# A change to a kernel

A Trainium2 kernel in raw Bass. Each change is traced through the code before it is run; then its result is given, and at the end why.

## The inputs

From the reference program:

~~~python
kernel_name = 'mk_recurrent_d1_jaxref_r4_a24a5a'
_drawn_inputs = setup_inputs
def setup_inputs(seed: int=0):
    np.random.seed(seed)
    _w = jnp.asarray
    def _L0_attn_setup():
        import jax, jax.numpy as jnp
        import numpy as np
        B, S, D, H = (4, 1024, 256, 16)
        DH = D // H
        key = jax.random.key(seed)
        ks = jax.random.split(key, 6)
        std = 0.02
        return {'hidden_states': jax.random.normal(ks[0], (B, S, D), jnp.float32), 'Wq': jax.random.normal(ks[1], (D, D), jnp.float32) * std, 'bq': jnp.zeros((D,), jnp.float32), 'Wqa': jax.random.normal(ks[2], (D, H), jnp.float32) * std, 'bqa': jnp.zeros((H,), jnp.float32), 'Wk': jax.random.normal(ks[3], (D, D), jnp.float32) * std, 'bk': jnp.zeros((D,), jnp.float32), 'Wka': jax.random.normal(ks[4], (D, H), jnp.float32) * std, 'bka': jnp.zeros((H,), jnp.float32), 'Wt': jax.random.normal(ks[5], (D, D), jnp.float32) * std, 'bt': jnp.zeros((D,), jnp.float32)}
    _L0_attn_in = _L0_attn_setup()
    def _L0_ffn_setup():
        import jax, jax.numpy as jnp
        import numpy as np
        B, S, H, F, E, K = (2, 256, 256, 512, 8, 2)
        key = jax.random.key(seed)
        ks = jax.random.split(key, 5)
        scale_h = 1.0 / np.sqrt(H)
        scale_f = 1.0 / np.sqrt(F)
        return {'inputs': jax.random.normal(ks[0], (B, S, H), dtype=jnp.float32), 'router_w': jax.random.normal(ks[1], (H, E), dtype=jnp.float32) * scale_h, 'w1': jax.random.normal(ks[2], (E, H, F), dtype=jnp.float32) * scale_h, 'w3': jax.random.normal(ks[3], (E, H, F), dtype=jnp.float32) * scale_h, 'w2': jax.random.normal(ks[4], (E, F, H), dtype=jnp.float32) * scale_f}
    _L0_ffn_in = _L0_ffn_setup()
    _d = {'L0_attn_hidden_states': _L0_attn_in['hidden_states'], 'L0_attn_Wq': _L0_attn_in['Wq'], 'L0_attn_bq': _L0_attn_in['bq'], 'L0_attn_Wqa': _L0_attn_in['Wqa'], 'L0_attn_bqa': _L0_attn_in['bqa'], 'L0_attn_Wk': _L0_attn_in['Wk'], 'L0_attn_bk': _L0_attn_in['bk'], 'L0_attn_Wka': _L0_attn_in['Wka'], 'L0_attn_bka': _L0_attn_in['bka'], 'L0_attn_Wt': _L0_attn_in['Wt'], 'L0_attn_bt': _L0_attn_in['bt'], 'L0_ffn_router_w': _L0_ffn_in['router_w'], 'L0_ffn_w1': _L0_ffn_in['w1'], 'L0_ffn_w3': _L0_ffn_in['w3'], 'L0_ffn_w2': _L0_ffn_in['w2']}
    _x0 = _d['L0_attn_hidden_states']
    _d['L0_attn_hidden_states'] = jax.random.normal(jax.random.fold_in(jax.random.key(seed), 1), (8, 1024, 256), dtype=_x0.dtype)
    del _x0
    return _d
def setup_inputs(seed=0):
    import zlib
    import numpy as np
    out = dict(_drawn_inputs(seed))
    spreads = {'L0_attn_bq': (0.0, 0.362),
     'L0_attn_bqa': (0.0, 0.8),
     'L0_attn_bk': (0.0, 0.8),
     'L0_attn_bka': (0.0, 0.8),
     'L0_attn_bt': (0.0, 0.357)}
    factors = {'L0_attn_Wqa': 64.0, 'L0_attn_Wk': 24.831, 'L0_attn_Wka': 8.0, 'L0_attn_Wt': 8.0}
    for name, (base, spread) in spreads.items():
        noise = np.random.default_rng([zlib.crc32(name.encode()), seed]).standard_normal(out[name].shape)
        drawn = base * np.exp(spread * noise) if base else spread * noise
        out[name] = jnp.asarray(drawn.astype(out[name].dtype))
    for name, factor in factors.items():
        out[name] = (out[name] * factor).astype(out[name].dtype)
    return out
~~~

## The kernel

This version passes the check below. Parts that the changes do not touch are left out, as marked.

~~~python
import concourse.bass as bass
from concourse import mybir
from contextlib import ExitStack
def recurrent_attention_moe(
    nc: bass.Bass,
    x_in: bass.AP,
    Wq_in: bass.AP,
    bq_in: bass.AP,
    Wqa_in: bass.AP,
    bqa_in: bass.AP,
    Wk_in: bass.AP,
    bk_in: bass.AP,
# ... lines 13 to 21 left out
):
# ... lines 23 to 31 left out
    P = 128
    B, S, D = x_in.shape
# ... lines 34 to 36 left out
    T = B * S
    NT = T // P
    KC = D // P
    FC = F // P
    BT = 4
    NB = NT // BT
    GB = 4
    NG = B // GB
    BPG = NB // NG
# ... lines 46 to 51 left out
    NR = 2 * NG
    BPR = NB // NR
    NTR = NT // NR
# ... lines 55 to 59 left out
    assert CH == FC * D and NS % 2 == 1 and E == BPG
# ... lines 61 to 67 left out
    assert TY == TPB == 2 * TQ
    SHARES = ((3, 3), (3, 3), (3, 3), (3, 3))
    SPLITS, at = [], 0
    for shares in SHARES:
        SPLITS.append([range(at, at + shares[0]), range(at + shares[0], at + sum(shares))])
        at += sum(shares)
    assert at == NCH
    x_t = x_in.rearrange("b s d -> (b s) d").rearrange("(n p) d -> p n d", p=P)
    out_t = out.rearrange("b s d -> (b s) d").rearrange("(n p) d -> p n d", p=P)
# ... lines 77 to 82 stand in the diff
    xs_t = xs_dram.rearrange("(n p) d -> p n d", p=P)
    ctx = ExitStack()
    with ctx:
        def sb(name, shape, dt):
            return ctx.enter_context(nc.sbuf_tensor(name, shape, dt))
        def sem(name):
            return ctx.enter_context(nc.semaphore(name))
        WR = sb("weights", [P, (NCH + 1) * 2 * CH], fp16)
        XX = sb("xn_both_ways", [P, 2 * BPG * BT * D], fp32)
        RA = sb("work", [P, RAW], fp32)
        AT = sb("attention_work", [P, 6 * D], fp32)
        Wq = sb("Wq", [P, KC, D], fp32)
        Wk = sb("Wk", [P, KC, D], fp32)
        WqT = sb("WqT", [P, KC, D], fp32)
# ... lines 97 to 99 left out
        before = sb("before", [P, P], bf16)
# ... lines 101 to 106 left out
        bcol = sb("bcol", [P, 2, KC], fp32)
        sbias = sb("sbias", [P, 2], fp32)
        pooled = sb("pooled", [P, 2, KC, B], fp32)
# ... lines 110 to 122 left out
        def view(region, at, shape, dt=fp32):
            n = 1
            for s in shape:
                n *= s
            size = {fp16: 2, bf16: 2}.get(dt, 4)
            v = region[:, at:at + n * size // 4]
            if dt != fp32:
                v = v.bitcast(dt)
            if len(shape) == 1:
                return v
            names = "abcd"[:len(shape)]
            kw = {c: s for c, s in zip(names[1:], shape[1:])}
            return v.rearrange("p (" + " ".join(names) + ") -> p " + " ".join(names), **kw)
        def weight_view(chunk):
            return WR[:, (chunk + 1) * 2 * CH:(chunk + 2) * 2 * CH].bitcast(fp32)
        XN = view(XX, 0, [BPG * BT, D])
        XNf = view(XX, 0, [BPG * BT * D])
        XT = view(XX, BPG * BT * D, [BPG * BT * KC * P])
        itemp = view(XX, BPG * BT * D, [NS], i32)
        XTt = view(XX, BPG * BT * D, [BPG * BT, D])
        XT4 = view(XX, BPG * BT * D, [BPG * BT, KC, P])
# ... lines 144 to 150 left out
        assert S == CH == 4 * D
# ... lines 152 to 155 left out
        IN_BLOCKS = NR - 2
        at_routing = [AT if part == IN_BLOCKS else RA[:, 2 * BW:4 * BW] for part in range(NR)]
# ... lines 158 to 163 left out
        assert 6 * NTR <= EJ and 9 * EJ + 3 * NS <= 2 * BW and 9 * EJ <= 6 * D and 2 * EJ <= 512
# ... lines 165 to 168 left out
        assert o + 2 * BW + 64 <= RAW
        GX = [[view(XX, (2 * q + s) * D, [2, KC, P], fp16) for s in range(SUB)] for q in range(2)]
        GXf = [view(XX, 2 * q * D, [SUB, 2 * D], fp16) for q in range(2)]
        XG = [view(XX, 4 * D + q * 2 * TS, [2, KC, TS], fp16) for q in range(2)]
        o = 4 * D + 4 * TS
        assert SUB == 2
        SG = view(XX, o, [FC, TS])
        HH = [view(XX, o + (1 + q) * FC * TS, [2, FC, TS], fp16) for q in range(2)]
        oy = o + 3 * FC * TS
        YB = [view(XX, oy + q * SUB * D, [SUB, D]) for q in range(2)]
        ot = oy + 2 * SUB * D
        YG = [[view(XX, (2 * q + c) * D, [D]) for c in range(2)] for q in range(TY)]
        assert 2 * TY * D <= ot
        XR = [view(XX, ot + q * D, [D]) for q in range(TQ)]
        OB = [view(XX, ot + (4 + q) * D, [D]) for q in range(TQ)]
        SF = [view(XX, ot + (8 + q) * D, [D]) for q in range(TQ)]
        XC = [view(XX, ot + (12 + q) * D, [KC, P]) for q in range(TQ)]
        of = ot + 16 * D
        assert of >= BPG * BT * D
        BE = view(XX, of, [B, D])
# ... lines 189 to 196 stand in the diff
        assert TQ * D <= 2 * BW
        PS = ctx.enter_context(nc.psum_tensor("PS", [P, 8, 512], fp32))
        psT = [PS[:, 2 * q:2 * q + 2, :].rearrange("p b (u t) -> p (b u) t", t=P) for q in range(2)]
        psTf = [PS[:, 2 * q:2 * q + 2, :].rearrange("p b n -> p (b n)") for q in range(2)]
        psS = PS[:, 4:6, :]
        psX = PS[:, 7, :]
        logits_at = 7 * 512 - (NR - 1) * NTR * E
        assert logits_at >= 6 * 512
        psL = PS[:, :, :].rearrange("p b n -> p (b n)")[:, logits_at:logits_at + NT * E].rearrange(
            "p (n e) -> p n e", e=E)
        bank = [5 if part == IN_BLOCKS else 2 for part in range(NR)]
        psRank = [PS[:, n, 0:EJ] for n in bank]
        psCnt = [PS[:, n, EJ:2 * EJ] for n in bank]
        psGU = [PS[:, f, :].rearrange("p (m t) -> p m t", m=2) for f in range(FC)]
        psXG = PS[:, 4:6, :].bitcast(fp16).rearrange("p b (c t) -> p b c t", t=TS)
        psY = PS[:, 6:8, :].rearrange("p b (s d) -> p b s d", d=D)
# ... lines 213 to 219 stand in the diff
        s_dc = sem("vector_chain")
        s_ac = sem("scalar_chain")
        s_turn = sem("pool_turn")
        s_vturn = sem("vector_turn")
        s_x = [sem(f"x_loaded{q}") for q in range(2)]
        s_var = sem("variance_ready")
        s_std = sem("std_ready")
# ... lines 227 to 249 left out
        s_pooled = sem("pooled_ready")
# ... lines 251 to 271 left out
        s_hh = sem("hidden_hi_ready")
        s_hl = sem("hidden_lo_ready")
        s_y = sem("expert_out_done")
        s_yb = sem("expert_out_copied")
        s_yst = sem("expert_out_stored")
        s_yfree = sem("expert_out_free")
        s_wtp = sem("out_weights_scaled")
        s_eff = sem("out_weights_folded")
# ... lines 280 to 286 stand in the diff
        s_xtst = sem("xnT_stored")
        s_s = sem("attention_out_done")
        s_f = sem("ffn_out_ready")
        s_sf = sem("gate_ready")
        s_o = sem("out_ready")
        s_ost = [sem(f"out_stored{q}") for q in range(TQ)]
        s_ofree = sem("out_free")
        block = ctx.enter_context(nc.Block())
        class Chain:
# ... lines 296 to 303 left out
            def leave(self, turns):
                assert self.n - self.at == self.steps, (self.n - self.at, self.steps)
                self.n, self.off = self.at + self.steps * turns, None
        @block.sync
        def _(sp):
            def load_constants():
                for dst, src in ((Wq, Wq_in), (Wk, Wk_in)):
                    sp.dma_start(dst[:, :, :], src.rearrange("(c p) n -> p c n", p=P)).then_inc(s_cl, 16)
                sp.dma_start(rw[:, :, :], router_in.rearrange("(c p) n -> p c n", p=P)).then_inc(s_cl, 16)
                for m, src in enumerate((bq_in, bk_in)):
                    for c in range(KC):
                        sp.dma_start(bcol[:, m, c:c + 1], src[c * P:(c + 1) * P].rearrange("(p a) -> p a", a=1)
                                     ).then_inc(s_cl, 16)
                sp.wait_ge(s_cm, 1)
                for dst, src in ((Wqa, Wqa_in), (Wka, Wka_in)):
                    sp.dma_start(dst[:, :, 0:H], src.rearrange("(c p) n -> p c n", p=P)).then_inc(s_cl, 16)
                for m, src in enumerate((bqa_in, bka_in)):
                    for b in range(GB):
                        sp.dma_start(sbias[HP * b:HP * b + H, m:m + 1],
                                     src.rearrange("(n a) -> n a", a=1)).then_inc(s_cl, 16)
# ... lines 324 to 346 left out
            def load_halves(i, q, first=False):
                if not first:
                    sp.wait_ge(s_sct[q], i * (2 * BT * 16))
                sp.dma_start(SC[q], rows(xs_t, i * 2 + q)).then_inc(s_scl[q], 16)
# ... lines 351 to 359 left out
            for q in range(2):
                load_halves(0, q, True)
            store_transposes(0)
            with sp.Fori(0, BPG // 2 - 2) as i:
                for q in range(2):
                    load_halves(i + 1, q)
# ... lines 366 to 370 left out
            for i in range(BPG // 2):
                for q in range(2):
                    store_block(i, 1, q, i * 2 + q + 3 < BPG)
                    if i == 0:
                        load_halves(BPG // 2 - 1, q)
                if i == BPG // 2 - 2:
                    for q in range(2):
                        load_halves(BPG // 2, q)
            store_transposes(1)
# ... lines 380 to 385 stand in the diff
                if e == E:
                    sp.wait_ge(s_zero, 16 * E)
# ... lines 388 to 401 stand in the diff
            for q in range(2):
                sp.wait_ge(s_sct[q], NB // 2 * (2 * BT * 16))
            def row_of(t):
                src = rowoff[0:1, t:t + 1] if isinstance(t, int) else rowoff[0:1, ds(t, 1)]
                return sp.value_load(src, min_val=0, max_val=E * RG - TS)
            def load_tile(t, q, first=False):
                row = row_of(t)
                if not first:
                    sp.wait_ge(s_xgt, t - 1)
                sp.dma_start(GXf[q], sorted_dram[ds(row, TS), :].rearrange("(s p) d -> p s d", p=P)
                             ).then_inc(s_g[q], 16)
            def store_tile(t, q):
                sp.wait_ge(s_yb, t + (1 + CREDIT))
                sp.dma_start(rows(y_t, t, SUB), YB[q]).then_inc(s_yst, 16)
                sp.wait_ge(s_yst, t * 16 + 16)
                sp.sem_inc(s_yfree, 1)
# ... lines 418 to 423 stand in the diff
                    store_tile(i * 2 + q, q)
            for t in range(NS - 3, NS):
                store_tile(t, t % 2)
            def load_tail(j, q):
                at = slice(j, j + 1) if isinstance(j, int) else ds(j, 1)
                sp.dma_start(XR[q], x_t[:, at, :]).then_inc(s_tx[q], 16)
                sp.dma_start(XC[q], xt_t[:, at, :].rearrange("p a (c t) -> p (a c) t", c=KC)).then_inc(s_tx[q], 16)
            def store_tail(i, q):
# ... lines 432 to 455 left out
        def _(pool):
# ... lines 457 to 501 left out
            for part in range(NR):
                pool.wait_ge(s_slots, part + 1)
                with pool.Fori(0, BPR // 2) as i:
                    for q in range(2):
                        scatter(i + part * (BPR // 2), q)
            pool.wait_ge(s_slots, NR + 1)
# ... lines 508 to 525 left out
        def _(act):
            a = nc.scalar
            ch = Chain(act, s_ac)
            def load_expert(e, q):
                for m, src in enumerate((w1_in, w3_in, w2_in)):
                    of = src[e:e + 1] if isinstance(e, int) else src[ds(e, 1)]
                    of = of.rearrange("a (c p) n -> p (a c) n", p=P)
# ... lines 533 to 535 left out
                    act.dma_start(dst.rearrange("p (c n) -> p c n", c=of.shape[1]), of).then_inc(s_w[q], 16)
            load_expert(0, 0)
            load_expert(1, 1)
            for m, dst in enumerate((WqT, WkT)):
# ... lines 540 to 549 left out
            def attention(n, split, after_probs=lambda: None):
                act.wait_ge(s_A, n + 1)
                a.copy(A.rearrange("p c n -> p (c n)"), psX[:, 0:KC * P]).then_inc(s_Ac, 1)
                for c in split[0]:
                    hi(c)
                act.wait_ge(s_mx, n + 1)
                a.activation(PR, psS.rearrange("p b n -> p (b n)"), ACT.Exp,
                             bias=small[:, 4:5], scale=SCALE, accum_out=small[:, 5:6]).then_inc(s_ex, 1)
                after_probs()
                act.wait_ge(s_pt, n + 1)
                a.copy(PT, psT[0]).then_inc(s_ptc, 1)
                for c in split[1]:
                    hi(c)
                act.wait_ge(s_pxt, n + 1)
                a.copy(pxT.rearrange("p c n -> p (c n)"), psX[:, 256:256 + KC * P]).then_inc(s_pxtc, 1)
# ... lines 565 to 576 left out
            def block_steps(i, grp, q, prefetch=False, first=False, more=True):
# ... lines 578 to 591 left out
                src = XN[:, m * BT:(m + 1) * BT, :] if isinstance(m, int) else XN[:, ds(m * BT, BT), :]
                a.activation(XS[q][:, :, 0, :], src, ACT.Copy, scale=XSC).then_inc(s_hi, 1)
# ... lines 594 to 611 left out
            def choice_weights():
                act.wait_ge(s_choice, NR)
                a.activation(imp[:, 1, :], imp[:, 1, :], ACT.Exp).then_inc(s_choice, 1)
# ... lines 615 to 619 left out
            attention(0, SPLITS[0])
            attention(1, SPLITS[1])
# ... lines 622 to 625 left out
            attention(2, SPLITS[2])
            attention(3, SPLITS[3], choice_weights)
# ... lines 628 to 632 left out
            def silu_hi(t, q):
                for h in range(2):
# ... lines 635 to 637 left out
                    a.activation(SG[:, 2 * h:2 * h + 2, :], PS[:, 2 * h:2 * h + 2, 0:TS], ACT.Silu,
# ... lines 639 to 681 left out
        def _(dve):
            v = nc.vector
            ch = Chain(dve, s_dc)
            wqa4 = Wqa[:, :, :].rearrange("p c (a h) -> p c a h", a=1).broadcast_to([P, KC, GB, HP])
            wka4 = Wka[:, :, :].rearrange("p c (a h) -> p c a h", a=1).broadcast_to([P, KC, GB, HP])
            def lo(c):
                k = 1 if c % 3 == 2 else 0
                for h in range(2):
# ... lines 690 to 693 left out
                    v.scalar_tensor_tensor(WR[:, at + CH:at + CH + CH // 2],
                                           weight_view(c)[:, h * CH // 2:(h + 1) * CH // 2], sc[:, k:k + 1],
                                           WR[:, at:at + CH // 2], ALU.mult, ALU.subtract).then_inc(s_wlo, 1)
            def attention(n, during_scores, during_sums):
                grp, k = n // 2, n % 2
                if not k:
                    v.tensor_copy(WA, wqa4).then_inc(s_wa, 1)
                else:
                    v.tensor_tensor(WA, wka4, pooled[:, 0, :, grp * GB:(grp + 1) * GB].rearrange("p c (b a) -> p c b a", a=1)
                                    .broadcast_to([P, KC, GB, HP]), ALU.mult).then_inc(s_wa, 1)
                dve.wait_ge(s_Ac, n + 1)
                ch(v.tensor_tensor(small[:, 6:7], psX[:, 500:501], sbias[:, k:k + 1], ALU.add))
                during_scores()
                dve.wait_ge(s_sc, n + 1)
                ch(v.reduce_max(small[:, 7:8], psS.rearrange("p b n -> p (b n)"), X))
                ch(v.tensor_tensor(small[:, 7:8], small[:, 7:8], small[:, 6:7], ALU.add))
                ch(v.tensor_tensor(small[:, 6:7], small[:, 6:7], small[:, 7:8], ALU.subtract))
                v.tensor_scalar(small[:, 4:5], small[:, 6:7], SCALE, None, ALU.mult).then_inc(s_mx, 1)
                dve.wait_ge(s_ex, n + 1)
                ch(v.reciprocal(small[:, 5:6], small[:, 5:6]))
                during_sums()
                dve.wait_ge(s_px, n + 1)
                v.tensor_scalar(pxn, psX[:, 0:D], small[:, 5:6], None, ALU.mult).then_inc(s_pxn, 1)
                dve.wait_ge(s_pv, n + 1)
                pv = psTf[1][:, 0:KC * P].rearrange("p (c b h) -> p c b h", c=KC, b=GB)
                own = A.rearrange("p c (b h) -> p c b h", b=GB)
                for c in range(KC):
                    mask = headmask[:, c, :].rearrange("p (a h) -> p a h", a=1).broadcast_to([P, GB, HP])
                    last = v.tensor_tensor(own[:, c], pv[:, c], mask, ALU.mult)
                ch(last)
                dst = pooled[:, k, :, grp * GB:(grp + 1) * GB]
                ch(v.tensor_reduce(dst, own, X, ALU.add))
                for c in range(KC):
                    last = v.tensor_scalar(dst[:, c, :], dst[:, c, :], bcol[:, k, c:c + 1], None, ALU.add)
                if not k:
                    last.then_inc(s_pooled, 1)
                    dve.wait_ge(s_pooled, n + 1)
                else:
                    ch(last)
                    v.tensor_tensor(dst, dst, pooled[:, 0, :, grp * GB:(grp + 1) * GB], ALU.mult).then_inc(s_pooled, 1)
# ... lines 734 to 736 left out
            def statistics(m, grp, q, nth):
# ... lines 738 to 746 left out
                v.tensor_scalar(small[:, 16 + 8 * q:16 + 8 * q + BT], meanvar[q][:, :, 1], EPS, None,
                                ALU.add).then_inc(s_var, 1)
# ... lines 749 to 752 left out
            def block_steps(i, grp, q, more=True, first=False):
# ... lines 754 to 760 left out
                ch(v.scalar_tensor_tensor(tmp, std, -0.5, std, ALU.mult, ALU.mult))
                ch(v.tensor_tensor(tmp, tmp, var, ALU.mult))
                ch(v.scalar_tensor_tensor(std, tmp, 1.5, std, ALU.add, ALU.mult))
                for u, row in enumerate(rows(m)):
                    last = v.tensor_scalar(row, row, meanvar[q][:, u, 0:1], std[:, u:u + 1],
                                           ALU.subtract, ALU.mult)
# ... lines 767 to 773 left out
                src = XN[:, m * BT:(m + 1) * BT, :] if isinstance(m, int) else XN[:, ds(m * BT, BT), :]
                v.scalar_tensor_tensor(XS[q][:, :, 1, :], src, XSC, XS[q][:, :, 0, :],
                                       ALU.mult, ALU.subtract).then_inc(s_lo, 1)
# ... lines 777 to 801 left out
            v.tensor_scalar(small_i[:, 0:2], small[:, 10:12], -1.0, 409.0, ALU.mult, ALU.add)
            ch(v.tensor_scalar(fe[:, 4:5], small[:, 10:11], -1.0, 259.0, ALU.mult, ALU.add))
# ... lines 804 to 806 left out
            v.tensor_scalar(fe[:, 2:3], fe[:, 0:1], -1.0, 254.0 - XSC_LOG, ALU.mult, ALU.add)
            v.tensor_scalar(fe[:, 3:4], fe[:, 1:2], -1.0, 254.0, ALU.mult, ALU.add)
            ch(v.tensor_scalar(fe[:, 5:6], fe[:, 4:5], -1.0, 254.0, ALU.mult, ALU.add))
            ch(v.tensor_copy(small_i[:, 0:6], fe[:, 0:6]))
            ch(v.tensor_scalar(sc[:, 0:6].bitcast(i32), small_i[:, 0:6], 23, None, ALU.logical_shift_left))
            v.tensor_tensor(sc[:, 6:7], sc[:, 2:3], sc[:, 4:5], ALU.mult)
            v.tensor_tensor(sc[:, 7:8], sc[:, 3:4], sc[:, 5:6], ALU.mult).then_inc(s_scale, 1)
            dve.wait_ge(s_scale, 1)
            def split(chunks):
                for c in chunks:
                    lo(c)
            taken = small[:, 48:56]
            n_t = small[:, 56:64]
            experts = iotaE[:, :].rearrange("p (e a) -> p e a", a=1).broadcast_to([P, E, NTR])
            resets = notfirst[:, :].rearrange("p (a j) -> p a j", a=1).broadcast_to([P, E, NTR])
            def over_e(ap):
                return ap.rearrange("p e j -> p j e")
            def each_e(ap):
                return ap.rearrange("p (a j) -> p a j", a=1).broadcast_to([P, E, NTR])
            def logits(part):
                dve.wait_ge(s_rt, BPG * (part // 2 + 1) if part != IN_BLOCKS else BPR * (part + 1))
                ch(v.tensor_copy(route[part][0][0], psL[:, part * NTR:(part + 1) * NTR, :].rearrange("p j e -> p e j")))
            def choices(part):
                (L, eq, cand, oh1, oh2, cum, cnt), rf, rc, rci, chosen = route[part]
                own = slice(part * NTR, (part + 1) * NTR)
                def choose(top, oh):
                    ch(v.reduce_max(top, over_e(L), X))
                    ch(v.tensor_tensor(eq, L, each_e(top), ALU.is_equal))
                    ch(v.scalar_tensor_tensor(cand, eq, -float(E), experts, ALU.mult, ALU.add))
                    ch(v.tensor_reduce(rc[2], over_e(cand), X, ALU.min))
                    ch(v.tensor_scalar(rc[2], rc[2], float(E), None, ALU.add))
                    ch(v.tensor_tensor(oh, experts, each_e(rc[2]), ALU.is_equal))
                choose(rc[0], oh1)
                ch(v.scalar_tensor_tensor(L, oh1, FAR, L, ALU.mult, ALU.add))
                choose(rc[1], oh2)
                v.tensor_tensor(imp[:, 1, own], rc[1], rc[0], ALU.subtract).then_inc(s_choice, 1)
                v.tensor_tensor(chosen.rearrange("p (e j) -> p e j", e=E), oh1, oh2, ALU.add).then_inc(s_rank, 1)
            def slots(part):
                (L, eq, slot, oh1, oh2, cum, cnt), rf, rc, rci, chosen = route[part]
                own = slice(part * NTR, (part + 1) * NTR)
                dve.wait_ge(s_rank, 2 * part + 2)
                v.tensor_copy(L, resets)
                ch(v.tensor_copy(cnt, psCnt[part].rearrange("p (e j) -> p e j", e=E)))
                ch(v.tensor_tensor_scan(rf[5], rf[0], rf[6], 0.0, ALU.mult, ALU.add))
                ch(v.tensor_copy(n_t, cum[:, :, NTR - 1]))
                ch(v.tensor_tensor(cum, cum, cnt, ALU.subtract))
                ch(v.tensor_tensor(slot, cum, psRank[part].rearrange("p (e j) -> p e j", e=E), ALU.add))
                if not part:
                    ch(v.tensor_scalar(taken, iotaE[:, :], float(RG), None, ALU.mult))
                ch(v.tensor_tensor(slot, slot, taken.rearrange("p (e a) -> p e a", a=1).broadcast_to([P, E, NTR]),
                                   ALU.add))
                for c, oh in enumerate((oh1, oh2)):
                    ch(v.tensor_tensor(eq, oh, slot, ALU.mult))
                    ch(v.tensor_reduce(rc[c], over_e(eq), X, ALU.add))
                    ch(v.tensor_copy(rci[c], rc[c]))
                    last = v.tensor_copy(rowidx[:, own, c], rci[c].bitcast(u32))
                last.then_inc(s_slots, 1)
                ch(v.tensor_tensor(taken, taken, n_t, ALU.add))
            def choice_weights():
                dve.wait_ge(s_choice, NR + 1)
                ch(v.tensor_scalar(imp[:, 0, :], imp[:, 1, :], 1.0, None, ALU.add))
                ch(v.reciprocal(imp[:, 0, :], imp[:, 0, :]))
                ch(v.tensor_tensor(imp[:, 1, :], imp[:, 0, :], imp[:, 1, :], ALU.mult))
            def tables():
                ends = small[:, 32:40]
                shift, steps = small[:, 16:24], small[:, 24:24 + E - 1]
                ones = small[:, 40:48]
                ch(v.scalar_tensor_tensor(n_t, iotaE[:, :], -float(RG), taken, ALU.mult, ALU.add))
                ch(v.tensor_scalar(small_i[:, 0:E], n_t, float(TS - 1), None, ALU.add))
                ch(v.tensor_scalar(small_i[:, 0:E], small_i[:, 0:E], TS.bit_length() - 1, None,
                                   ALU.logical_shift_right))
                ch(v.tensor_copy(n_t, small_i[:, 0:E]))
                ch(v.memset(ones, 1.0))
                ch(v.tensor_tensor_scan(ends, ones, n_t, 0.0, ALU.mult, ALU.add))
                ch(v.tensor_tensor(shift, ends, n_t, ALU.subtract))
                ch(v.tensor_scalar(shift, shift, float(TS), None, ALU.mult))
                ch(v.scalar_tensor_tensor(shift, iotaE[:, :], -float(RG), shift, ALU.mult, ALU.add))
                v.tensor_tensor(steps, shift[:, 1:E], shift[:, 0:E - 1], ALU.subtract)
                v.tensor_copy(zoff[:, 0:E], taken)
                v.tensor_scalar(zoff[:, E:E + 1], n_t[:, E - 1:E], float(TS), float((E - 1) * RG), ALU.mult, ALU.add)
                ch(v.tensor_scalar(tb[2], iotaT[:, :], ends[:, E - 1:E], float(TS), ALU.min, ALU.mult))
                ch(v.tensor_scalar(n_t, n_t, -float(TS), float(RG), ALU.mult, ALU.add))
                ch(v.tensor_scalar(tb[0], iotaT[:, :], ends[:, 0:1], None, ALU.is_ge))
                ch(v.scalar_tensor_tensor(tb[2], tb[0], n_t[:, 0:1], tb[2], ALU.mult, ALU.add))
                for e in range(1, E - 1):
                    ch(v.tensor_scalar(tb[1], iotaT[:, :], ends[:, e:e + 1], None, ALU.is_ge))
                    v.tensor_tensor(tb[0], tb[0], tb[1], ALU.add)
                    ch(v.scalar_tensor_tensor(tb[2], tb[1], n_t[:, e:e + 1], tb[2], ALU.mult, ALU.add))
                v.tensor_scalar(woff[:, :], tb[0], float(3 * 2 * CH), None, ALU.mult)
                v.tensor_copy(rowoff[:, :], tb[2]).then_inc(s_tables, 1)
            dve.wait_ge(s_cl, 16 * LOADS)
            dve.wait_ge(s_cm, 2)
            attention(0, lambda: (logits(0), choices(0), split(SPLITS[0][0])), lambda: (slots(0), split(SPLITS[0][1])))
            attention(1, lambda: (logits(1), choices(1), split(SPLITS[1][0])), lambda: (slots(1), split(SPLITS[1][1])))
# ... lines 901 to 912 stand in the diff
                        last = v.tensor_scalar(WTP[b % 2][:, c, :], Wt[:, c, :], pooled[:, 1, c, b:b + 1], None,
                                               ALU.mult)
# ... lines 915 to 922 stand in the diff
            ch(v.tensor_copy(past, both.bitcast(i32)))
            ch(v.tensor_scalar(of_y, past, shift[:, 0:1], None, ALU.add))
            for e in range(1, E):
                ch(v.tensor_scalar(beyond, past, float(e * RG), steps[:, e - 1:e], ALU.is_ge, ALU.mult))
                ch(v.tensor_tensor(of_y, of_y, beyond, ALU.add))
            ch(v.tensor_copy(past.bitcast(i32), of_y))
            for q in range(2):
                dve.wait_ge(s_sct[q], NB // 2 * (2 * BT * 16))
            v.tensor_copy(both, past.bitcast(u32)).then_inc(s_slots, 1)
            def hidden(t, q):
                for h in range(2):
                    dve.wait_ge(s_sg, t * 2 + (h + 1))
                    v.scalar_tensor_tensor(SG[:, 2 * h:2 * h + 2, :], PS[:, 2 * h:2 * h + 2, TS:2 * TS],
                                           sc[:, 6:7], SG[:, 2 * h:2 * h + 2, :], ALU.mult, ALU.mult
# ... lines 937 to 945 left out
            def batch(b, more=True):
                def ffn(u):
# ... lines 948 to 951 left out
                    v.scalar_tensor_tensor(FF[q], YG[u % TY][1], w, FF[q], ALU.mult, ALU.add).then_inc(s_f, 1)
                def result(u):
# ... lines 954 to 957 left out
                    bias = BE[:, b, :] if isinstance(b, int) else BE[:, ds(b, 1), :].rearrange("p a n -> p (a n)")
                    ch(v.tensor_tensor(OB[q], psAtt[q], bias, ALU.add))
                    dve.wait_ge(s_sf, j + 1)
                    ch(v.tensor_tensor(OB[q], OB[q], SF[q], ALU.mult))
                    dve.wait_ge(s_tx[q], b * (32 * TPB // TQ) + (32 * (u // TQ) + 32))
                    v.tensor_tensor(OB[q], OB[q], XR[q], ALU.add).then_inc(s_o, 1)
                if isinstance(b, int) and b == 0:
                    return ffn(0)
                for u in range(TPB):
# ... lines 967 to 972 stand in the diff
                batch(b)
            ch.leave(B - 1)
            batch(B - 1, more=False)
        @block.tensor
        def _(pe):
            t_ = nc.tensor
            pe.wait_ge(s_cl, 16 * LOADS)
            pe.wait_ge(s_cm, 2)
            for m, W in enumerate((Wq, Wk)):
                for hc in range(KC):
                    for kc in range(KC):
                        last = t_.transpose(psT[m][:, hc * KC + kc, :], W[:, kc, hc * P:(hc + 1) * P], identf[:, :])
                last.then_inc(s_wT, 1)
            pe.wait_ge(s_wTc, 2)
            def attention(n, after_scores=lambda: None):
                grp, k = n // 2, n % 2
                W, WT = ((Wq, WqT), (Wk, WkT))[k]
                WAf = WA.rearrange("p c b h -> p c (b h)")
                pe.wait_ge(s_wa, n + 1)
                for dc in range(KC):
                    for hc in range(KC):
                        t_.matmul(psX[:, dc * P:(dc + 1) * P], WT[:, hc, dc * P:(dc + 1) * P], WAf[:, hc, :],
                                  start=hc == 0, stop=hc == KC - 1)
                for hc in range(KC):
                    last = t_.matmul(psX[:, 500:501], WAf[:, hc, :], bcol[:, k, hc:hc + 1],
                                     start=hc == 0, stop=hc == KC - 1)
                last.then_inc(s_A, 1)
                pe.wait_ge(s_Ac, n + 1)
                pe.wait_ge(s_xtb, BPG * (grp + 1))
                for hf in range(2):
                    for kc in range(KC):
                        for b in range(GB):
                            n0 = b * TPB + hf * BT
                            last = t_.matmul(psS[HP * b:HP * (b + 1), hf, :], A[:, kc, HP * b:HP * (b + 1)],
                                             XT4[:, n0:n0 + BT, kc, :], start=kc == 0, stop=kc == KC - 1)
                last.then_inc(s_sc, 1)
                after_scores()
                pe.wait_ge(s_ex, n + 1)
                for j in range(TPB):
                    last = t_.transpose(psT[0][:, j, :], PR[:, j * P:(j + 1) * P], identf[:, :])
                last.then_inc(s_pt, 1)
                pe.wait_ge(s_ptc, n + 1)
                for j in range(TPB):
                    for b in range(GB):
                        last = t_.matmul(psX[HP * b:HP * (b + 1), 0:D], PT[:, j, HP * b:HP * (b + 1)],
                                         XN[:, b * TPB + j, :], start=j == 0, stop=j == TPB - 1)
                last.then_inc(s_px, 1)
                pe.wait_ge(s_pxn, n + 1)
                for kc in range(KC):
                    last = t_.transpose(psX[:, D + kc * P:D + (kc + 1) * P], pxn[:, kc * P:(kc + 1) * P],
                                        identf[:, :])
                last.then_inc(s_pxt, 1)
                pe.wait_ge(s_pxtc, n + 1)
                for hc in range(KC):
                    for kc in range(KC):
                        last = t_.matmul(psTf[1][:, hc * P:(hc + 1) * P], W[:, kc, hc * P:(hc + 1) * P],
                                         pxT[:, kc, :], start=kc == 0, stop=kc == KC - 1)
                last.then_inc(s_pv, 1)
            def transpose(n, q):
                pe.wait_ge(s_lo, n + 1)
                for u in range(BT):
                    for kc in range(KC):
                        for hl in range(2):
                            last = t_.matmul(psT[q][:, u * KC + kc, :], XS[q][:, u, hl, kc * P:(kc + 1) * P],
                                             identh[:, :], start=hl == 0, stop=hl == 1)
                last.then_inc(s_tr, 1)
            def norms(m, q, ws):
                for w in ws:
# ... lines 1041 to 1044 left out
                    for c in range(parts):
                        last = t_.matmul(psNorm[r][:, 0:width], onesb[:, :], SQ[r][:, c * width:(c + 1) * width],
                                         start=c == 0, stop=c == parts - 1)
                    last.then_inc(s_nm, 1)
            def router(n, q):
                pe.wait_ge(s_xtb, n + 1)
                for u in range(BT):
                    j = n * BT + u
                    dst = psL[:, j, :] if isinstance(j, int) else psL[:, ds(j, 1), :]
                    for kc in range(KC):
                        last = t_.matmul(dst, XTB[q][:, u, kc, :], rw[:, kc, :], start=kc == 0, stop=kc == KC - 1)
                last.then_inc(s_rt, 1)
            def ranks(part):
                chosen = route[part][4]
                pe.wait_ge(s_rank, 2 * part + 1)
                t_.matmul(psRank[part], before[:, :], chosen, start=True, stop=True)
                t_.matmul(psCnt[part], onesb[:, :], chosen, start=True, stop=True).then_inc(s_rank, 1)
            def blocks(grp):
# ... lines 1063 to 1078 left out
                if grp == NG - 1:
# ... lines 1080 to 1084 left out
            attention(0, lambda: ranks(0))
            pe.wait_ge(s_pooled, 1)
            attention(1, lambda: ranks(1))
            pe.wait_ge(s_pooled, 2)
            blocks(1)
            attention(2, lambda: ranks(NR - 1))
            pe.wait_ge(s_pooled, 3)
            attention(3)
            pe.wait_ge(s_pooled, 4)
            pe.wait_ge(s_bq, 1)
            for b in range(B):
                pe.wait_ge(s_wtp, b + 1)
                if b >= 2:
# ... lines 1098 to 1111 stand in the diff
                src = woff[0:1, t:t + 1] if isinstance(t, int) else woff[0:1, ds(t, 1)]
                return pe.value_load(src, min_val=0, max_val=WMAX)
            def transposes(t, q, nth):
                pe.wait_ge(s_g[q], nth * 16 + 16)
                for s in range(SUB):
                    for c in range(2 * KC):
                        last = t_.transpose(psXG[:, q, c, s * P:(s + 1) * P], GX[q][s][:, c // KC, c % KC, :],
                                            identh[:, :])
                last.then_inc(s_xgt, 1)
            def gate_up(t, q):
                w = offset(t)
                pe.wait_ge(s_xg, t + 1)
                for h in range(2):
                    if not (isinstance(t, int) and t == 0):
                        pe.wait_ge(s_h, t * 2 + (h - 1))
                    for f in range(2 * h, 2 * h + 2):
                        for m in range(2):
                            n = 0
                            for kc in range(KC):
                                for wl, xl in ((0, 0), (0, 1), (1, 0)):
                                    at = m * 2 * CH + wl * CH + kc * F + f * P
                                    last = t_.matmul(psGU[f][:, m, :], WR[:, ds(w + at, P)], XG[q][:, xl, kc, :],
# ... lines 1134 to 1136 left out
            def down(t, q):
# ... lines 1138 to 1140 left out
                for s in range(SUB):
                    n = 0
                    for f in range(FC):
                        for hl, wl in ((0, 0), (0, 1), (1, 0)):
                            at = 2 * 2 * CH + wl * CH + f * D
                            last = t_.matmul(psY[:, q, s, :], HH[q][:, hl, f, s * P:(s + 1) * P],
# ... lines 1147 to 1165 left out
            with pe.Fori(0, B) as b:
                for u in range(TPB):
# ... lines 1168 to 1170 left out
                    for kc in range(KC):
                        last = t_.matmul(psAtt[q], XC[q][:, kc, :], WE[:, ds(b, 1), kc, :],
# ... lines 1173 to 1177 left out
def kernel(**inputs):
# ... lines 1179 to 1184 left out
    for name in _INS:
        a = _np.ascontiguousarray(inputs[name])
        arrays[f"in_{name}_dram"] = a
        args.append(nc.dram_tensor(f"in_{name}_dram", a.shape, _mybir.dt.from_np(a.dtype), kind="ExternalInput").ap())
    shape = inputs[_INS[0]].shape
    args.append(nc.dram_tensor("out_0_dram", shape, _mybir.dt.float32, kind="ExternalOutput").ap())
# ... lines 1191 to 1193 left out
~~~

## The check

Each version is built for the chip and then run in the instruction-level simulator with its race detector on. The run must end, and the outputs must be finite and agree with the reference within bounds. A version can fail by a data race, a semaphore race, a deadlock, NaN or inf, wrong values, a read of memory that it has not written, or a refusal by the build. The simulator fills memory that was never written with NaN and refuses most reads of bytes that still belong to an earlier tile.

## Change 1, to the kernel above

~~~diff
--- before.py
+++ after.py
@@ -77,6 +77,7 @@
     xs_dram = nc.dram_tensor("xs_dram", (T, 2 * D), fp16).ap()
     sorted_dram = nc.dram_tensor("sorted_dram", (E * RG, 2 * D), fp16).ap()
     y_dram = nc.dram_tensor("y_dram", (NS * TS, D), fp32).ap()
+    be_dram = nc.dram_tensor("be_dram", (B, D), fp32).ap()
     y_t = y_dram.rearrange("(n p) d -> p n d", p=P)
     xt_dram = nc.dram_tensor("xt_dram", (T, D), fp32).ap()
     xt_t = xt_dram.rearrange("(n p) d -> p n d", p=P)
@@ -189,8 +190,9 @@
         Wt = view(XX, of + B * D, [KC, D])
         WTP = [view(XX, of + (B + 2 + 2 * q) * D, [KC, D]) for q in range(2)]
         brow = view(XX, of + (B + 6) * D, [2, D])
-        bqrep = view(XX, of + (B + 8) * D, [KC, P])
-        assert of + (B + 9) * D <= 2 * BPG * BT * D
+        bqk = view(XX, of + (B + 8) * D, [KC, B])
+        be8 = view(XX, of + (B + 9) * D, [D])
+        assert of + (B + 10) * D <= 2 * BPG * BT * D and KC * B <= D
         WE = view(RA, 0, [B, KC, D])
         assert B * KC * D <= 4 * BW
         FF = [view(RA, 4 * BW + q * D, [D]) for q in range(TQ)]
@@ -213,7 +215,7 @@
         psNorm = [PS[:, 4 + q, :] for q in range(2)]
         psAtt = [PS[:, q, 0:D] for q in range(TQ)]
         psEff = [PS[:, q, :].rearrange("p (c n) -> p c n", c=KC) for q in range(2)]
-        psBe = [PS[:, 2 + q, 0:D] for q in range(2)]
+        psBe = PS[0:B, 2, 0:D]
         s_cl = sem("constants_loaded")
         s_cm = sem("constants_made")
         s_pc = sem("pool_chain")
@@ -280,7 +282,11 @@
         s_we = sem("out_weights_ready")
         s_tc = sem("tail_column_ready")
         s_tl = sem("out_weights_loaded")
-        s_bq = sem("query_bias_spread")
+        s_bq = sem("bias_products_ready")
+        s_be = sem("bias_sums_done")
+        s_be8 = sem("biases_ready")
+        s_best = sem("biases_stored")
+        s_beld = sem("biases_spread")
         s_fa = sem("first_expert_weighted")
         s_tg = [sem(f"tail_gathered{q}") for q in range(TY)]
         s_tx = [sem(f"tail_x_loaded{q}") for q in range(TQ)]
@@ -380,6 +386,9 @@
             with sp.Fori(0, BPR // 2) as i:
                 for q in range(2):
                     load_halves(i + (BPG // 2 + 1), q)
+            for i in range(BPG // 2 + 1 + BPR // 2, NB // 2):
+                for q in range(2):
+                    load_halves(i, q)
             sp.wait_ge(s_tables, 1)
             zeros = zerosh[:, :].rearrange("p (s d) -> p s d", s=1).broadcast_to([P, SUB * 2, D])
             for e in range(E + 1):
@@ -388,14 +397,11 @@
                 row = sp.value_load(zoff[0:1, e:e + 1], min_val=0, max_val=E * RG - TS)
                 sp.dma_start(sorted_dram[ds(row, TS), :].rearrange("(p s) (c d) -> p (s c) d", p=P, d=D), zeros
                              ).then_inc(s_zero, 16)
-            for i in range(BPG // 2 + 1 + BPR // 2, NB // 2):
-                for q in range(2):
-                    load_halves(i, q)
             sp.wait_ge(s_sc, 2 * NG)
             sp.wait_ge(s_xtst, NB // 2 * 16)
             sp.dma_start(Wt, Wt_in.rearrange("(c p) n -> p c n", p=P)).then_inc(s_tl, 16)
             for m, src in enumerate((bq_in, bt_in)):
-                sp.dma_start(brow[:, m, :], src.rearrange("(a n) -> a n", a=1).broadcast_to([P, D])
+                sp.dma_start(brow[0:B, m, :], src.rearrange("(a n) -> a n", a=1).broadcast_to([B, D])
                              ).then_inc(s_tl, 16)
             sp.wait_ge(s_px, 2 * NG)
             sp.wait_ge(s_zero, 16 * (E + 1))
@@ -418,6 +424,10 @@
             load_tile(0, 0, True)
             load_tile(1, 1, True)
             load_tile(2, 0)
+            sp.wait_ge(s_be8, 1)
+            sp.dma_start(be_dram[:, :], be8[0:B, :]).then_inc(s_best, 16)
+            sp.wait_ge(s_best, 16)
+            sp.dma_start(BE, be_dram.rearrange("(a b) n -> a b n", a=1).broadcast_to([P, B, D])).then_inc(s_beld, 16)
             with sp.Fori(0, (NS - 3) // 2) as i:
                 for q in range(2):
                     load_tile(i * 2 + (3 + q), 1 - q)
@@ -901,12 +911,14 @@
             blocks(1, lambda: (logits(IN_BLOCKS), choices(IN_BLOCKS)), lambda: slots(IN_BLOCKS))
             logits(NR - 1)
             attention(2, lambda: (choices(NR - 1), split(SPLITS[2][0])),
-                      lambda: (slots(NR - 1), tables(), split(SPLITS[2][1])))
-            attention(3, lambda: split(SPLITS[3][0]), lambda: (choice_weights(), split(SPLITS[3][1])))
+                      lambda: (slots(NR - 1), split(SPLITS[2][1])))
+            attention(3, lambda: (tables(), split(SPLITS[3][0])), lambda: (choice_weights(), split(SPLITS[3][1])))
             dve.wait_ge(s_tl, 16 * 3)
-            v.tensor_copy(bqrep, bcol[:, 0, :].rearrange("p (c a) -> p c a", a=1).broadcast_to([P, KC, P])
-                          ).then_inc(s_bq, 1)
-            ch(v.tensor_tensor(brow[:, 0, :], brow[:, 0, :], brow[:, 1, :], ALU.add))
+            dve.wait_ge(s_pooled, 2 * NG)
+            for c in range(KC):
+                last = v.tensor_scalar(bqk[:, c, :], pooled[:, 1, c, :], bcol[:, 0, c:c + 1], None, ALU.mult)
+            last.then_inc(s_bq, 1)
+            ch(v.tensor_tensor(brow[0:B, 0, :], brow[0:B, 0, :], brow[0:B, 1, :], ALU.add))
             for b in range(B + 1):
                 if b < B:
                     for c in range(KC):
@@ -915,8 +927,9 @@
                     last.then_inc(s_wtp, 1)
                 if b:
                     dve.wait_ge(s_eff, b)
-                    v.tensor_tensor(WE[:, b - 1], psEff[(b - 1) % 2], Wq[:, :, :], ALU.add)
-                    v.tensor_tensor(BE[:, b - 1, :], psBe[(b - 1) % 2], brow[:, 0, :], ALU.add).then_inc(s_we, 1)
+                    v.tensor_tensor(WE[:, b - 1], psEff[(b - 1) % 2], Wq[:, :, :], ALU.add).then_inc(s_we, 1)
+            dve.wait_ge(s_be, 1)
+            v.tensor_tensor(be8[0:B, :], psBe, brow[0:B, 0, :], ALU.add).then_inc(s_be8, 1)
             shift, steps = small[:, 16:24], small[:, 24:24 + E - 1]
             of_y, past, beyond = (view(AT, n * 2 * NT, [2 * NT]) for n in range(3))
             both = rowidx[:, :, :].rearrange("p j c -> p (j c)")
@@ -967,6 +980,7 @@
                     if more or u < TPB - 1:
                         ffn(u + 1)
                     result(u)
+            dve.wait_ge(s_beld, 16)
             batch(0)
             with dve.Fori(0, B - 1) as b:
                 ch.enter(b, 2 * TPB)
@@ -1098,14 +1112,15 @@
                     pe.wait_ge(s_we, b - 1)
                 for dc in range(KC):
                     for hc in range(KC):
-                        t_.matmul(psEff[b % 2][:, dc, :], WqT[:, hc, dc * P:(dc + 1) * P], WTP[b % 2][:, hc, :],
-                                  start=hc == 0, stop=hc == KC - 1)
-                for hc in range(KC):
-                    last = t_.matmul(psBe[b % 2], bqrep[:, hc, :], WTP[b % 2][:, hc, :],
-                                     start=hc == 0, stop=hc == KC - 1)
+                        last = t_.matmul(psEff[b % 2][:, dc, :], WqT[:, hc, dc * P:(dc + 1) * P], WTP[b % 2][:, hc, :],
+                                         start=hc == 0, stop=hc == KC - 1)
                 last.then_inc(s_eff, 1)
+            for hc in range(KC):
+                last = t_.matmul(psBe, bqk[:, hc, :], Wt[:, hc, :], start=hc == 0, stop=hc == KC - 1)
+            last.then_inc(s_be, 1)
             pe.wait_ge(s_tables, 1)
             pe.wait_ge(s_we, B)
+            pe.wait_ge(s_be8, 1)
             pe.wait_ge(s_wlo, 2 * NCH)
             WMAX = (E - 1) * 3 * 2 * CH
             def offset(t):
~~~

### Trace

1. Hunks in order.
 - `be_dram` (B, D) is added.
 - `bqrep` is replaced by `bqk` [KC,B] and `be8` [D] in XX, and the size assert moves to B+10.
 - `psBe` becomes one 8-partition slice of bank 2.
 - Semaphores `s_be`, `s_be8`, `s_best`, `s_beld` are new.
 - On sync, the last `load_halves` move ahead of `s_tables`; `brow` shrinks to 8 partitions; a store and a broadcast load of the biases follow `load_tile(2, 0)`.
 - On vector, `tables()` moves from attention 2 to the scores of attention 3. `bqk` is formed, BE is no longer written per batch, `be8` is formed once, and `s_beld` is awaited before `batch(0)`.
 - On tensor, the per-batch bias matmuls go, two go after the loop, and `s_be8` is awaited.

2. Sizes. B=8, S=1024, D=256, KC=2, FC=4; NT=64, NB=16, NG=2, BPG=8, NR=4, BPR=4, NTR=16. XX is 2·8·4·D = 64D words. With TS = SUB·P = 256 = D: o=8D, oy=20D, ot=24D, of=40D. BE is 40D–48D, Wt 48–50D, WTP 50–54D, brow 54–56D, bqk from 56D (16 words), be8 57–58D. The assert reads 58D ≤ 64D and 16 ≤ 256; no two views overlap.

3. Does the moved `load_halves` form a cycle? The range is 4+1+2=7 to 8, so i=7 only. It waits for `s_sct[q]` ≥ 7·128, which needs blocks 12 and 13 scattered. Those belong to part 3, released by `pool.wait_ge(s_slots, 4)`. Vector gives that in `slots(NR - 1)` inside attention 2, still there. `slots(3)` needs `s_rank` 8, from `attention(2, lambda: ranks(NR - 1))`. None of these waits on sync's later work, so sync passes and reaches `s_tables`. No cycle appears.

4. Do the zero fills now meet the scatters? Rows start at `zoff[e]` = `taken`, the end of each expert's rows, while scatters write below it. The scatter of blocks 14 and 15 could overlap the fills in time before too; the addresses differ. The last fill still has `sp.wait_ge(s_zero, 16 * E)`, and sorted rows are read only after `s_zero` 16·9 and the full `s_sct`.

5. `tables()` inside the scores of attention 3: what might it damage? Attention keeps `small[:, 4:8]`; tables use `small[:, 16:31]`, 32:48 and 48:64. The value in `small[:, 6:7]`, written before `during_scores()`, survives. `taken`, last written by `ch(v.tensor_tensor(taken, taken, n_t, ALU.add))` in slots(3), is untouched by the rest of attention 2. `shift` and `steps` are needed after the attention; `choice_weights` touches only `imp`, and `statistics` (writing small from 16) belongs to the blocks, which are finished.

6. The placement of `tb` is in left-out lines. The assert `9 * EJ + 3 * NS <= 2 * BW` fits three NS-long rows behind part 3's routing area in `RA[:, 2 * BW:4 * BW]`, and choices(3) already uses that area during scores. WE overwrites that part of RA only later, on vector itself. No printed line shows a conflict.

7. Consumers of the tables: sync and tensor both wait `s_tables` 1 before `value_load`. Vector raises it without waiting on either, and before its own wait for `s_sc` 4. Sync then loads Wt after `s_sc` 4, and vector's `s_tl` 48 counts Wt plus two brow loads: three. The chain ends.

8. `bqk`: vector waits `s_tl` 48, then `s_pooled` 4. Each attention increments `s_pooled` once, four in all, so pooled[:,1] of both groups has landed. XX at 56D held XT; the last XT4 reads raise `s_sc` 4 and the stores raise `s_xtst`, both awaited by sync before the loads behind `s_tl`. The write is ordered.

9. Does tensor read Wt too early? It waits `s_bq` 1, which vector raises after `s_tl`, so ordering carries over to the direct Wt read. The increment sits on the second `tensor_scalar`; the Trainium skill states strict FIFO for VectorE, so the c=0 half is written first.

10. Bias values: lhsT `bqk[:, hc, :]` [128,8], rhs `Wt[:, hc, :]` [128,256], output [8,256] at partition 0: sum over h of bq·pooled·Wt. Earlier it was bq times WTP, with WTP = Wt·pooled: the same sum with factors regrouped. Adding `brow[0:B, 0, :]` = bq+bt, closed by `ch`, gives row b as before.

11. Bank 2: its previous content is pv of attention 3 through psTf[1], read by vector before `s_pooled` 4, which tensor awaits. During the bias matmuls vector may still read psEff in banks 0 and 1, a different bank. psGU[2] later overwrites bank 2, but `pe.wait_ge(s_be8, 1)` stands first. `start` is on hc=0 only and no other group is open in the bank, so the `has_written` clearing described by the Trainium skill harms nothing.

12. The loop over b: `s_eff` now sits on the last psEff matmul. Vector writes WTP[b%2] at b=2 after waiting `s_eff` 1 at b=1; tensor reuses psEff at b=2 after `s_we` 1. `s_we` rises once per WE, total 8 = B. At b=8 vector waits `s_eff` 8, then `s_be` 1, which tensor reaches without needing `s_we` 8. No mutual wait.

13. `be8` is one vector instruction with one PSUM input, all operands from partition 0. Sync's store takes only rows 0:8, the rows written. `s_best` 16 is awaited before the reload, as the Trainium skill requires of a DMA that reads what another wrote. The source [1,8,256] broadcast to [128,8,256] matches BE's shape.

14. Can sync stall at `s_be8`? It has passed `load_tile(2, 0)`, which needs `s_xgt` 1; tensor makes that only after its own `s_be8` wait. The wait is met already.

15. BE's bytes: 40D–48D held XT; sync itself waited `s_sc` 4 and the stores. The expert views end at or below 40D. Every vector read of BE is in `result`, behind `dve.wait_ge(s_beld, 16)`. That DMA was issued before the tile loop, so the wait ends.

16. No fault follows from the printed lines. The riskiest new access is the BE broadcast load into former XT space followed by vector's reads; sync's `s_sc` wait and `dve.wait_ge(s_beld, 16)` close both sides. Next is `tables()` during live scores, where `tb` is not printed. The forecast is a pass.

Verdict before the run: it passes the check (chance of passing: 86 in 100).

### Result

The version passed the check.

## Why change 1 passed

A near version failed with a data race:

~~~text
RaceCondition: Single-core race (core 0)
READ(pooled) without proper synchronization with prior op WRITE(pooled) which is DVE instruction #598, but this READ is only synchronized with DVE instructions through #597.
Prior Instruction I-3325 : DVE TensorTensor wait:S[vector_chain]>=273 out=[dt.float32@pooled_set+20:[[32, 128], [8, 2], [1, 4]]] in=[dt.float32@pooled_set+20:[[32, 128], [8, 2], [1, 4]], dt.float32@pooled_set+4:[[32, 128], [8, 2], [1, 4]]] op=AluOpType.mult  update:S[pooled_ready]++1
[cut]
~~~

From that version to this one:

~~~diff
--- before.py
+++ after.py
@@ -915,4 +915,5 @@
             attention(3, lambda: (tables(), split(SPLITS[3][0])), lambda: (choice_weights(), split(SPLITS[3][1])))
             dve.wait_ge(s_tl, 16 * 3)
+            dve.wait_ge(s_pooled, 2 * NG)
             for c in range(KC):
                 last = v.tensor_scalar(bqk[:, c, :], pooled[:, 1, c, :], bcol[:, 0, c:c + 1], None, ALU.mult)
~~~

The easiest place to break is the new read of `pooled` on the vector engine. The last `pooled` write of `attention(3, ...)` is `v.tensor_tensor(dst, dst, pooled[:, 0, ...], ALU.mult).then_inc(s_pooled, 1)`. It raises `s_pooled` and is not wrapped in `ch(...)`. The new `bqk` instructions read `pooled[:, 1, c, :]` on the same engine, and `dve.wait_ge(s_pooled, 2 * NG)` stands between them. Each of four attentions raises `s_pooled` once, so 4 proves the last write done.

The near version lacks only that line. Its message names the write: output at `pooled_set+20`, which is plane 1 (16) plus column 4, group 1 of that multiply, with `pooled_ready` as its update. The cut message does not print the reader; the `bqk` `tensor_scalar` is the likely one. `s_tl` 48 counts DMA loads and does not cover the multiply; the #597 of the message is likely the instruction that the multiply itself awaits through `vector_chain`.

Before the change, `ch(v.tensor_tensor(brow...))` stood ahead of the first printed `pooled` read after that attention, the `WTP` scaling. It likely protected that read; the body of `Chain` is not printed. The rule comes from the message and the Trainium skill: engine order alone does not make a same-engine read after write safe.

On a chip. No chip run of this version is shown, and a pass in the simulator leaves that open.

The trace in hindsight. The forecast was right. Step 8 decided it: it put the `s_pooled` 4 wait ahead of `bqk` and counted one increment per attention. Step 16 ranked the BE load riskiest, though the near failure sat at step 8's wait.

Step 4 is too broad in "could overlap the fills in time before too": formerly `sp.wait_ge(s_zero, 16 * E)` preceded the loads of blocks 14 and 15, so eight of nine fills had finished and only the ninth could overlap their scatters. Its "the addresses differ" also rests on `RG`, which is not printed, and its "`zoff[e]` = `taken`" is false for the ninth fill, whose row is the last expert's `n_t` times `TS` plus `(E-1) * RG`. Step 6 rests on the unprinted place of `tb`, and step 5 leaves out `small_i`, which `tables()` also writes. Step 7's "without waiting on either" holds only inside `tables()`: vector gets there after `s_Ac` 4, which needs tensor's `s_A` 4, raised before tensor's wait on `s_tables`. The result settles these doubts for the simulator only.

To carry over. When a new instruction becomes the first reader of a value that the same vector engine just wrote, check that a wait that covers that write, such as one on the writer's own increment or on that of a later vector compute instruction, or an explicit drain, stands between them; a wait on DMA loads does not by itself cover it.
